# Layer-norm statistics on the Vector engine: ordering against residual writes, and a new derivation of the negated mean

A Trainium2 kernel in raw Bass, reviewed for correctness before it was run.

## The reference

~~~python
import numpy as np
import jax
import jax.numpy as jnp
def _softmax(x, axis=-1):
    return jax.nn.softmax(x, axis=axis)
def _gelu(x):
    return jax.nn.gelu(x, approximate=True)
def _silu(x):
    return jax.nn.silu(x)
def _sigmoid(x):
    return jax.nn.sigmoid(x)
def _layernorm(x, axis=-1, eps=1e-05):
    m = jnp.mean(x, axis=axis, keepdims=True)
    v = jnp.var(x, axis=axis, keepdims=True)
    return (x - m) / jnp.sqrt(v + eps)
def _scatter_add(tgt, idx, src, axis=0):
    return tgt.at[idx].add(src)
def _segment_sum(src, seg, n):
    return jax.ops.segment_sum(src, seg, n)
kernel_name = 'mk_macaron_d1_jaxref_r4_919c31'
def setup_inputs(seed: int=0):
    np.random.seed(seed)
    _w = jnp.asarray
    def _L0_attn_setup():
        import jax, jax.numpy as jnp
        import numpy as np
        THETA = 10000.0
        def _rope(x, cos, sin):
            xr = x.reshape(*x.shape[:-1], -1, 2)
            x0, x1 = (xr[..., 0], xr[..., 1])
            o0 = x0 * cos - x1 * sin
            o1 = x0 * sin + x1 * cos
            return jnp.stack([o0, o1], axis=-1).reshape(x.shape)
        key = jax.random.key(seed)
        ks = jax.random.split(key, 7)
        B, S, D = (4, 512, 256)
        sd = 1.0 / np.sqrt(D)
        return {'x': jax.random.normal(ks[0], (B, S, D), dtype=jnp.float32), 'wq_w': jax.random.normal(ks[1], (D, D), dtype=jnp.float32) * sd, 'wq_b': jax.random.normal(ks[2], (D,), dtype=jnp.float32) * 0.01, 'wk_w': jax.random.normal(ks[3], (D, D), dtype=jnp.float32) * sd, 'wk_b': jax.random.normal(ks[4], (D,), dtype=jnp.float32) * 0.01, 'wv_w': jax.random.normal(ks[5], (D, D), dtype=jnp.float32) * sd, 'wv_b': jax.random.normal(ks[6], (D,), dtype=jnp.float32) * 0.01}
    _L0_attn_in = _L0_attn_setup()
    def _L0_ffn_setup():
        import jax, jax.numpy as jnp
        import numpy as np
        DIM = 256
        HIDDEN = 768
        SCALE = 1.0 / 127.0
        def _dequant(w_int, dtype):
            return w_int.astype(dtype) * jnp.asarray(SCALE, dtype)
        key = jax.random.key(seed)
        k_x, k_g, k_u, k_d = jax.random.split(key, 4)
        x = jax.random.normal(k_x, (4, 512, DIM), dtype=jnp.float32)
        w_gate = jax.random.randint(k_g, (HIDDEN, DIM), -127, 128, dtype=jnp.int32)
        w_up = jax.random.randint(k_u, (HIDDEN, DIM), -127, 128, dtype=jnp.int32)
        w_down = jax.random.randint(k_d, (DIM, HIDDEN), -127, 128, dtype=jnp.int32)
        return {'x': x, 'w_gate': w_gate, 'w_up': w_up, 'w_down': w_down}
    _L0_ffn_in = _L0_ffn_setup()
    _d = {'L0_attn_x': _L0_attn_in['x'], 'L0_attn_wq_w': _L0_attn_in['wq_w'], 'L0_attn_wq_b': _L0_attn_in['wq_b'], 'L0_attn_wk_w': _L0_attn_in['wk_w'], 'L0_attn_wk_b': _L0_attn_in['wk_b'], 'L0_attn_wv_w': _L0_attn_in['wv_w'], 'L0_attn_wv_b': _L0_attn_in['wv_b'], 'L0_ffn_w_gate': _L0_ffn_in['w_gate'], 'L0_ffn_w_up': _L0_ffn_in['w_up'], 'L0_ffn_w_down': _L0_ffn_in['w_down']}
    _x0 = _d['L0_attn_x']
    _d['L0_attn_x'] = jax.random.normal(jax.random.fold_in(jax.random.key(seed), 1), (16, 512, 256), dtype=_x0.dtype)
    del _x0
    return _d
def reference(L0_attn_x, L0_attn_wq_w, L0_attn_wq_b, L0_attn_wk_w, L0_attn_wk_b, L0_attn_wv_w, L0_attn_wv_b, L0_ffn_w_gate, L0_ffn_w_up, L0_ffn_w_down):
    def _L0_attn_ref(x, wq_w, wq_b, wk_w, wk_b, wv_w, wv_b):
        import jax, jax.numpy as jnp
        import numpy as np
        THETA = 10000.0
        def _rope(x, cos, sin):
            xr = x.reshape(*x.shape[:-1], -1, 2)
            x0, x1 = (xr[..., 0], xr[..., 1])
            o0 = x0 * cos - x1 * sin
            o1 = x0 * sin + x1 * cos
            return jnp.stack([o0, o1], axis=-1).reshape(x.shape)
        B, S, D = x.shape
        q = jnp.einsum('bsd,ed->bse', x, wq_w) + wq_b
        k = jnp.einsum('bsd,ed->bse', x, wk_w) + wk_b
        v = jnp.einsum('bsd,ed->bse', x, wv_w) + wv_b
        inv_freq = 1.0 / THETA ** (jnp.arange(0, D, 2, dtype=jnp.float32) / D)
        ang = jnp.arange(S, dtype=jnp.float32)[:, None] * inv_freq[None, :]
        cos, sin = (jnp.cos(ang), jnp.sin(ang))
        q = _rope(q, cos, sin)
        k = _rope(k, cos, sin)
        scores = jnp.einsum('bqd,bkd->bqk', q, k) / jnp.sqrt(jnp.float32(D))
        probs = jax.nn.softmax(scores.astype(jnp.float32), axis=-1)
        return jnp.einsum('bqk,bkd->bqd', probs, v)
    def _L0_ffn_ref(x, w_gate, w_up, w_down):
        import jax, jax.numpy as jnp
        import numpy as np
        DIM = 256
        HIDDEN = 768
        SCALE = 1.0 / 127.0
        def _dequant(w_int, dtype):
            return w_int.astype(dtype) * jnp.asarray(SCALE, dtype)
        wg = _dequant(w_gate, x.dtype)
        wu = _dequant(w_up, x.dtype)
        wd = _dequant(w_down, x.dtype)
        gate = jnp.einsum('bsd,hd->bsh', x, wg)
        up = jnp.einsum('bsd,hd->bsh', x, wu)
        h = jax.nn.silu(gate) * up
        return jnp.einsum('bsh,dh->bsd', h, wd)
    x = L0_attn_x
    x = x + 0.5 * _L0_ffn_ref(_layernorm(x, axis=-1), L0_ffn_w_gate, L0_ffn_w_up, L0_ffn_w_down)
    x = x + _L0_attn_ref(_layernorm(x, axis=-1), L0_attn_wq_w, L0_attn_wq_b, L0_attn_wk_w, L0_attn_wk_b, L0_attn_wv_w, L0_attn_wv_b)
    x = x + 0.5 * _L0_ffn_ref(_layernorm(x, axis=-1), L0_ffn_w_gate, L0_ffn_w_up, L0_ffn_w_down)
    return x
_drawn_inputs = setup_inputs
def setup_inputs(seed=0):
    import zlib
    import numpy as np
    out = dict(_drawn_inputs(seed))
    spreads = {}
    factors = {'L0_attn_wq_w': 22.76,
     'L0_attn_wq_b': 200.0,
     'L0_attn_wk_w': 22.744,
     'L0_attn_wk_b': 200.0,
     'L0_attn_wv_w': 22.726,
     'L0_attn_wv_b': 200.0}
    for name, (base, spread) in spreads.items():
        noise = np.random.default_rng([zlib.crc32(name.encode()), seed]).standard_normal(out[name].shape)
        drawn = base * np.exp(spread * noise) if base else spread * noise
        out[name] = jnp.asarray(drawn.astype(out[name].dtype))
    for name, factor in factors.items():
        out[name] = (out[name] * factor).astype(out[name].dtype)
    return out
~~~

## The kernel before

This version failed with a data race:

~~~text
RaceCondition: Single-core race (core 0)
READ(mid) without proper synchronization with prior op WRITE(mid) which is DVE instruction #71, but this READ is only synchronized with DVE instructions through #69.
Prior Instruction I-1570 : DVE TensorScalarPtr wait:S[out_ready]>=4 out=[dt.float32@mid_set+768:[[3072, 128], [1, 256]]] in=[dt.float32@out_ps_set:[[512, 128], [1, 256]], 0.00000012204748818946457, dt.float32@x_first_set+768:[[1024, 128], [1, 256]]] op0=AluOpType.mult reverse0=False op1=AluOpType.add reverse1=False apply_transpose=False is_tensor_scalar_addr=False is_scalar_tensor_tensor=True is_tensor_tensor_scan=False negate_second_output=False  update:S[out_taken]++1
Current Instruction I-1573 : DVE BNStats out=[dt.float32@bn_set+18:[[24, 128], [1, 6]]] in=[dt.float32@mid_set+768:[[3072, 128], [1, 256]]]  update:S[bn_done]++1
~~~

~~~python
from contextlib import ExitStack
import numpy as np
import concourse.bass as bass
from concourse import mybir
F32 = mybir.dt.float32
F32R = mybir.dt.float32r
I32 = mybir.dt.int32
ALU = mybir.AluOpType
ACT = mybir.ActivationFunctionType
AX_X = mybir.AxisListType.X
P = 128
BATCHES, TOKENS, D = 16, 512, 256
HIDDEN = 768
TILES = TOKENS // P
DC = D // P
CHUNKS = HIDDEN // P
SLOTS = 2 * CHUNKS
EPS = 1e-5
THETA = 10000.0
WEIGHT_SCALE = 1.0 / 127.0
GATE, UP, DOWN = range(3)
Q, K, V = range(3)
FIRST, ATTEND, SECOND, SECOND_DOWN, AHEAD = "first", "attend", "second", "second_down", "ahead"
LAG = {AHEAD: -1, FIRST: 0, ATTEND: 1, SECOND: 2, SECOND_DOWN: 3}
START, STEADY, STEADY_END, END = -1, 4, 15, BATCHES + 3
ORDER = {
    "chunk": [(s, FIRST if s < CHUNKS else SECOND) for s in range(SLOTS)],
    "norm": [("n3a", SECOND), ("n3b", SECOND), ("n1a", AHEAD), ("n1b", AHEAD), ("n2a", FIRST), ("n2b", FIRST)],
    "turn": [("n2b", ATTEND), ("n3a", SECOND), ("n3b", SECOND), ("n1a", AHEAD), ("p0", ATTEND),
             ("p1", ATTEND), ("n1b", AHEAD), ("p2", ATTEND), ("p3", ATTEND), ("n2a", FIRST)],
    "out": [(f"second{t}", SECOND_DOWN) for t in range(TILES)]
    + [(name, stage) for t in range(TILES) for name, stage in ((f"attend{t}", ATTEND), (f"first{t}", FIRST))],
}
def active(stage, i):
    return 0 <= i - LAG[stage] < BATCHES
class Step:
    def __init__(self, i, r=None):
        self.i, self.r = i, r
    def has(self, stage):
        return active(stage, self.i)
    def start(self, kind):
        n = sum(active(stage, j) for j in range(START, self.i) for _, stage in ORDER[kind])
        return n if self.r is None else self.r * len(ORDER[kind]) + n
    def before(self, kind, use):
        names = [name for name, _ in ORDER[kind]]
        return self.start(kind) + sum(active(stage, self.i) for _, stage in ORDER[kind][:names.index(use)])
    def after(self, kind, use):
        stage = dict(ORDER[kind])[use]
        return self.before(kind, use) + active(stage, self.i)
    def times(self, stage, per, k):
        n = per * (self.i - LAG[stage]) + k
        return n if self.r is None else self.r * per + n
def reuse(eng, sem, value):
    if not isinstance(value, int) or value > 0:
        eng.wait_ge(sem, value)
def build(nc, x, wq, bq, wk, bk, wv, bv, w_gate, w_up, w_down, rope, out):
    with ExitStack() as ctx:
        def sb(name, shape, dt=F32):
            return ctx.enter_context(nc.sbuf_tensor(name, shape, dt))
        def bank(name):
            return ctx.enter_context(nc.psum_tensor(name, [P, 512], F32))
        def sem(name):
            return ctx.enter_context(nc.semaphore(name))
        ffn_hi, ffn_lo = sb("ffn_hi", [P, 3, DC * HIDDEN], F32R), sb("ffn_lo", [P, 3, DC * HIDDEN], F32R)
        qkv_hi, qkv_lo = sb("qkv_hi", [P, 3, DC * D], F32R), sb("qkv_lo", [P, 3, DC * D], F32R)
        rope_sb = sb("rope_sb", [P, 2, TOKENS])
        ident = sb("ident", [P, P])
        ones = sb("ones", [P, P])
        ones_r = sb("ones_r", [2, P], F32R)
        qk_bias = sb("qk_bias", [P, 2, DC])
        v_bias = sb("v_bias", [2, D])
        v_bias_lo = sb("v_bias_lo", [1, D], F32R)
        v_bias_parts = sb("v_bias_parts", [2, D], F32R)
        minus_half = sb("minus_half", [P, 2])
        lo_squares = sb("lo_squares", [P, 3])
        lo_total = sb("lo_total", [P, 1])
        wide_flag = sb("wide_flag", [1, 1], I32)
        x_in = sb("x_in", [P, TILES, D])
        x_first = sb("x_first", [P, TILES, D])
        mid = sb("mid", [P, 3, TILES, D])
        x_attend, x_norm3, x_second = (mid[:, n] for n in range(3))
        xn = sb("xn", [P, 2, 2, D])
        bn = sb("bn", [P, 2, 2, 6])
        mean_var = sb("mean_var", [P, 2, 2, 2])
        var_eps, minus_mean = sb("var_eps", [P, 2, 2]), sb("minus_mean", [P, 2, 2])
        rstd, shift = sb("rstd", [P, 2, 2]), sb("shift", [P, 2, 2])
        xt_hi = {n: sb(f"xt_hi{n}", [P, DC, TOKENS], F32R) for n in (1, 2, 3)}
        xt_lo = {n: sb(f"xt_lo{n}", [P, DC, TOKENS], F32R) for n in (1, 2, 3)}
        gated = sb("gated", [P, 2, TOKENS])
        hid = sb("hid", [P, 3, TOKENS])
        hid_hi = {f: sb(f"hid_hi_{f}", [P, CHUNKS, TOKENS], F32R) for f in (FIRST, SECOND)}
        hid_lo = {f: sb(f"hid_lo_{f}", [P, CHUNKS, TOKENS], F32R) for f in (FIRST, SECOND)}
        turned_qk = sb("turned_qk", [P, 2, DC, TOKENS])
        cross = sb("cross", [P, DC, TOKENS])
        qk_hi, qk_lo = sb("qk_hi", [P, 2, DC, TOKENS], F32R), sb("qk_lo", [P, 2, DC, TOKENS], F32R)
        v_hi, v_lo = sb("v_hi", [P, TILES, D], F32R), sb("v_lo", [P, TILES, D], F32R)
        minus_max, exp_bias = sb("minus_max", [P, TILES]), sb("exp_bias", [P, TILES])
        prob_sum, prob_inv = sb("prob_sum", [P, TILES]), sb("prob_inv", [P, TILES])
        prob = sb("prob", [P, 2, TOKENS])
        pt_hi, pt_lo = sb("pt_hi", [P, TILES, P], F32R), sb("pt_lo", [P, TILES, P], F32R)
        raw = {
            GATE: mid[:].rearrange("p n t d -> p (n t d)")[:, 0:CHUNKS * D],
            UP: mid[:].rearrange("p n t d -> p (n t d)")[:, CHUNKS * D:2 * CHUNKS * D],
            DOWN: turned_qk[:].rearrange("p n c t -> p (n c t)")[:, 0:DC * HIDDEN],
        }
        raw_qkv = {
            Q: cross[:].rearrange("p c t -> p (c t)")[:, 0:DC * D],
            K: cross[:].rearrange("p c t -> p (c t)")[:, DC * D:2 * DC * D],
            V: turned_qk[:].rearrange("p n c t -> p (n c t)")[:, DC * HIDDEN:DC * HIDDEN + DC * D],
        }
        gate_ps, up_ps = [bank("gate_ps0"), bank("gate_ps1")], [bank("up_ps0"), bank("up_ps1")]
        att_ps = [bank("att_ps0"), bank("att_ps1")]
        turn_ps, out_ps = bank("turn_ps"), bank("out_ps")
        setup_ps = [*gate_ps, *up_ps, *att_ps]
        w_loaded = [sem(f"w_loaded{n}") for n in range(6)]
        const_loaded, made, cast, setup_turned, setup_hi, setup_lo = (
            sem(n) for n in ("const_loaded", "made", "cast", "setup_turned", "setup_hi", "setup_lo"))
        bias_split, bias_placed, squared, total_ready, total_copied, flag_ready = (
            sem(n) for n in ("bias_split", "bias_placed", "squared", "total_ready", "total_copied", "flag_ready"))
        x_loaded, x_first_copied, x_second_copied, stored = (
            sem(n) for n in ("x_loaded", "x_first_copied", "x_second_copied", "stored"))
        bn_done, aggregated, spread_ready, rstd_ready, shift_ready, normed = (
            sem(n) for n in ("bn_done", "aggregated", "spread_ready", "rstd_ready", "shift_ready", "normed"))
        turned, turned_hi, turned_lo = sem("turned"), sem("turned_hi"), sem("turned_lo")
        gate_ready, up_ready, tanh_ready, silu_ready, hid_ready, hid_hi_ready, hid_lo_ready = (
            sem(n) for n in ("gate_ready", "up_ready", "tanh_ready", "silu_ready", "hid_ready", "hid_hi_ready", "hid_lo_ready"))
        out_ready, out_taken = sem("out_ready"), sem("out_taken")
        qk_ready, qk_taken, rotated, qk_hi_ready, qk_lo_ready = (
            sem(n) for n in ("qk_ready", "qk_taken", "rotated", "qk_hi_ready", "qk_lo_ready"))
        v_ready, v_hi_ready, v_lo_ready = sem("v_ready"), sem("v_hi_ready"), sem("v_lo_ready")
        score_ready, max_ready, bias_ready, exp_ready, inv_ready = (
            sem(n) for n in ("score_ready", "max_ready", "bias_ready", "exp_ready", "inv_ready"))
        gate_blocks = [raw[GATE].rearrange("p (h d) -> p h d", d=D)[:, h, c * P:(c + 1) * P]
                       for c in range(DC) for h in range(CHUNKS)]
        up_blocks = [raw[UP].rearrange("p (h d) -> p h d", d=D)[:, h, c * P:(c + 1) * P]
                     for c in range(DC) for h in range(CHUNKS)]
        down_blocks = [raw[DOWN].rearrange("p (c q h) -> p c h q", c=DC, h=CHUNKS)[:, c, h, :]
                       for h in range(CHUNKS) for c in range(DC)]
        qkv_blocks = {w: [raw_qkv[w].rearrange("p (c d) -> p c d", c=DC)[:, c, dc * P:(dc + 1) * P]
                          for dc in range(DC) for c in range(DC)] for w in (Q, K, V)}
        groups = []
        for n, blocks in ((GATE, gate_blocks), (UP, up_blocks), (DOWN, down_blocks)):
            for g in range(0, len(blocks), 4):
                groups.append((n, blocks[g:g + 4], ffn_hi[:, n, g * P:(g + 4) * P], ffn_lo[:, n, g * P:(g + 4) * P]))
        for w in (Q, K, V):
            groups.append((3 + w, qkv_blocks[w], qkv_hi[:, w, :], qkv_lo[:, w, :]))
        GROUPS = len(groups)
        norm_source = {"n1": x_in, "n2": x_attend, "n3": x_norm3}
        half = {"a": 0, "b": 1}
        def turned_x(parts, name):
            h = half[name[2]]
            return parts[int(name[1])][:, :, h * 2 * P:(h + 1) * 2 * P]
        def chunk_stage(s):
            return FIRST if s < CHUNKS else SECOND
        def run(eng, iteration, steady_end=STEADY_END):
            for i in range(START, STEADY):
                iteration(Step(i))
            with eng.Fori(0, steady_end - STEADY) as r:
                iteration(Step(STEADY, r))
            for i in range(steady_end, END):
                iteration(Step(i))
        block = ctx.enter_context(nc.Block())
        @block.sync
        def _(sp):
            sp.dma_start(raw[GATE].bitcast(I32), w_gate.rearrange("(p h) d -> p (h d)", h=CHUNKS)).then_inc(w_loaded[GATE], 16)
            sp.dma_start(raw[UP].bitcast(I32), w_up.rearrange("(p h) d -> p (h d)", h=CHUNKS)).then_inc(w_loaded[UP], 16)
            sp.dma_start(x_in[:], x[0].rearrange("(p t) d -> p t d", t=TILES)).then_inc(x_loaded, 16)
            sp.dma_start(raw[DOWN].bitcast(I32).rearrange("p (c n) -> p c n", c=DC),
                         w_down.rearrange("(c p) n -> p c n", p=P)).then_inc(w_loaded[DOWN], 16)
            sp.wait_ge(bias_split, 2)
            sp.dma_start(v_bias_parts[1:2, :].bitcast(F32), v_bias_lo[0:1, :].bitcast(F32)).then_inc(bias_placed, 16)
            def batch(s, stage, later=0):
                n = s.i - LAG[stage] + later
                return n if s.r is None else sp.snap(s.r + n)
            def iteration(s):
                if s.has(SECOND_DOWN):
                    finished = out[batch(s, SECOND_DOWN)].rearrange("(p t) d -> p t d", t=TILES)
                    sp.wait_ge(out_taken, s.after("out", "second3"))
                    sp.dma_start(finished, x_second).then_inc(stored, 16)
                if s.has(SECOND):
                    if s.has(SECOND_DOWN):
                        sp.wait_ge(stored, s.times(SECOND_DOWN, 16, 16))
                    else:
                        sp.wait_ge(normed, s.after("norm", "n3b"))
                    sp.dma_start(x_second, x_norm3).then_inc(x_second_copied, 16)
                if s.has(AHEAD):
                    if s.has(FIRST):
                        sp.wait_ge(out_taken, s.after("out", "first3"))
                    else:
                        sp.wait_ge(normed, s.after("norm", "n1b"))
                    sp.dma_start(x_first[:], x_in[:]).then_inc(x_first_copied, 16)
                if active(AHEAD, s.i + 1):
                    coming = x[batch(s, AHEAD, 1)].rearrange("(p t) d -> p t d", t=TILES)
                    sp.wait_ge(x_first_copied, s.times(AHEAD, 16, 16))
                    sp.dma_start(x_in[:], coming).then_inc(x_loaded, 16)
            run(sp, iteration, STEADY_END - 1)
            sp.wait_ge(stored, 16 * BATCHES)
        @block.gpsimd
        def _(pool):
            pool.memset(ident[:], 0.0).then_inc(made, 1)
            pool.memset(ones[:], 1.0).then_inc(made, 1)
            pool.memset(minus_half[:], -0.5).then_inc(made, 1)
            pool.wait_ge(made, 1)
            pool.affine_select(out=ident[:], in_=ident[:], compare_op=ALU.not_equal, fill=1.0,
                               base=0, pattern=[[-1, P]], channel_multiplier=1).then_inc(made, 1)
            def inverse_std(s, name):
                h = half[name[2]]
                n = s.before("norm", name)
                pool.wait_ge(spread_ready, (n + 1) * 2)
                nc.gpsimd.tensor_tensor(rstd[:, h], var_eps[:, h], minus_half[:], ALU.pow).then_inc(rstd_ready, 1)
                pool.wait_ge(rstd_ready, n + 1)
                nc.gpsimd.tensor_tensor(shift[:, h], minus_mean[:, h], rstd[:, h], ALU.mult).then_inc(shift_ready, 1)
            def hidden_lo(s, slot):
                n = s.before("chunk", slot)
                f = chunk_stage(slot)
                pool.wait_ge(hid_hi_ready, n + 1)
                nc.gpsimd.tensor_tensor(hid_lo[f][:, slot % CHUNKS], hid[:, slot % 3],
                                        hid_hi[f][:, slot % CHUNKS].bitcast(F32), ALU.subtract).then_inc(hid_lo_ready, 1)
            def rotate(s, w):
                pool.wait_ge(qk_taken, s.times(ATTEND, 2, w + 1))
                nc.gpsimd.tensor_tensor(turned_qk[:, w, 0], turned_qk[:, w, 0], cross[:, 0], ALU.subtract)
                nc.gpsimd.tensor_tensor(turned_qk[:, w, 1], turned_qk[:, w, 1], cross[:, 1], ALU.add).then_inc(rotated, 1)
            def rotated_lo(s, w):
                pool.wait_ge(qk_hi_ready, s.times(ATTEND, 2, w + 1))
                nc.gpsimd.tensor_tensor(qk_lo[:, w], turned_qk[:, w], qk_hi[:, w].bitcast(F32),
                                        ALU.subtract).then_inc(qk_lo_ready, 1)
            def iteration(s):
                for slot in range(SLOTS):
                    if slot == 2 and s.has(ATTEND):
                        rotated_lo(s, Q)
                    if slot == 3 and s.has(ATTEND):
                        rotated_lo(s, K)
                    for at, name, stage in ((0, "n3a", SECOND), (2, "n3b", SECOND), (5, "n1a", AHEAD),
                                            (7, "n1b", AHEAD), (9, "n2a", FIRST), (11, "n2b", FIRST)):
                        if at == slot and s.has(stage):
                            inverse_std(s, name)
                    if s.has(chunk_stage(slot)):
                        hidden_lo(s, slot)
                    if slot == 1 and s.has(ATTEND):
                        rotate(s, Q)
                    if slot == 2 and s.has(ATTEND):
                        rotate(s, K)
            run(pool, iteration)
        @block.scalar
        def _(act):
            for w, weight in ((Q, wq), (K, wk)):
                act.dma_start(raw_qkv[w], weight.rearrange("(p c) d -> p (c d)", c=DC)).then_inc(w_loaded[3 + w], 16)
            act.dma_start(raw_qkv[V].rearrange("p (c d) -> p c d", c=DC),
                          wv.rearrange("(c p) d -> p c d", p=P)).then_inc(w_loaded[3 + V], 16)
            act.dma_start(rope_sb[:], rope.rearrange("n p t -> p n t")).then_inc(const_loaded, 16)
            for w, bias in ((Q, bq), (K, bk)):
                act.dma_start(qk_bias[:, w], bias.rearrange("(p c) -> p c", c=DC)).then_inc(const_loaded, 16)
            for row in range(2):
                act.dma_start(v_bias[row:row + 1, :], bv.rearrange("(a d) -> a d", a=1)).then_inc(const_loaded, 16)
            for g, (_, _, hi, _) in enumerate(groups):
                act.wait_ge(setup_turned, g + 1)
                nc.scalar.activation(hi, setup_ps[g % len(setup_ps)][:], ACT.Copy).then_inc(setup_hi, 1)
            act.wait_ge(setup_lo, GROUPS)
            for n, scratch in ((GATE, raw[GATE]), (UP, raw[UP]), (DOWN, raw[DOWN])):
                nc.scalar.activation(scratch, ffn_lo[:, n].bitcast(F32), ACT.Square,
                                     accum_out=lo_squares[:, n:n + 1]).then_inc(squared, 1)
            def normalise(s, name):
                n = s.before("norm", name)
                h = half[name[2]]
                act.wait_ge(shift_ready, n + 1)
                before = {"n3a": s.start("turn"), "n3b": s.after("turn", "n2b"), "n1a": s.after("turn", "n3a"),
                          "n1b": s.after("turn", "n3b"), "n2a": s.after("turn", "n1a"), "n2b": s.after("turn", "n1b")}[name]
                reuse(act, turned, before)
                for u in range(2):
                    last = nc.scalar.activation(xn[:, h, u], norm_source[name[:2]][:, 2 * h + u], ACT.Identity,
                                                bias=shift[:, h, u:u + 1], scale=rstd[:, h, u:u + 1])
                last.then_inc(normed, 1)
            def norm_hi(s, name):
                act.wait_ge(turned, s.before("turn", name) + 1)
                if name[:2] == "n1":
                    reuse(act, up_ready, s.after("chunk", CHUNKS - 1))
                elif name == "n2a":
                    reuse(act, v_ready, s.times(FIRST, 2, 0))
                elif name == "n3a":
                    reuse(act, up_ready, s.start("chunk"))
                nc.scalar.activation(turned_x(xt_hi, name), turn_ps[:].rearrange("p (c t) -> p c t", c=DC),
                                     ACT.Copy).then_inc(turned_hi, 1)
            def tanh(s, slot):
                act.wait_ge(gate_ready, s.before("chunk", slot) + 1)
                nc.scalar.activation(gated[:, slot % 2], gate_ps[slot % 2][:], ACT.Tanh,
                                     scale=0.5 * WEIGHT_SCALE).then_inc(tanh_ready, 1)
            def hidden_hi(s, slot):
                f = chunk_stage(slot)
                act.wait_ge(hid_ready, s.before("chunk", slot) + 1)
                if slot == 0:
                    reuse(act, out_ready, s.start("out"))
                if slot == CHUNKS:
                    reuse(act, out_ready, s.after("out", "second3"))
                nc.scalar.activation(hid_hi[f][:, slot % CHUNKS], hid[:, slot % 3], ACT.Copy).then_inc(hid_hi_ready, 1)
            def rotated_hi(s, w):
                act.wait_ge(rotated, s.times(ATTEND, 2, w + 1))
                nc.scalar.activation(qk_hi[:, w], turned_qk[:, w], ACT.Copy).then_inc(qk_hi_ready, 1)
            def values_hi(s, pair):
                if pair == 0:
                    reuse(act, out_ready, s.start("out"))
                act.wait_ge(v_ready, s.times(ATTEND, 2, pair + 1))
                nc.scalar.activation(v_hi[:, 2 * pair:2 * pair + 2], att_ps[pair][:].rearrange("p (u d) -> p u d", u=2),
                                     ACT.Copy).then_inc(v_hi_ready, 1)
            def exponent(s, t):
                reuse(act, turned, s.start("turn") if t < 2 else s.after("turn", f"p{t - 2}"))
                act.wait_ge(bias_ready, s.times(ATTEND, TILES, t + 1))
                nc.scalar.activation(prob[:, t % 2], att_ps[t % 2][:], ACT.Exp, bias=exp_bias[:, t:t + 1],
                                     scale=D ** -0.5, accum_out=prob_sum[:, t:t + 1]).then_inc(exp_ready, 1)
            def prob_hi(s, t):
                act.wait_ge(turned, s.before("turn", f"p{t}") + 1)
                reuse(act, out_ready, s.start("out") if t == 0 else s.after("out", f"attend{t - 1}"))
                nc.scalar.activation(pt_hi[:], turn_ps[:].rearrange("p (k q) -> p k q", k=TILES),
                                     ACT.Copy).then_inc(turned_hi, 1)
            def iteration(s):
                attend = s.has(ATTEND)
                for slot in range(SLOTS):
                    if s.has(chunk_stage(slot)):
                        tanh(s, slot)
                    for at, name, stage in ((0, "n2b", ATTEND), (1, "n3a", SECOND), (3, "n3b", SECOND),
                                            (6, "n1a", AHEAD), (8, "n1b", AHEAD), (10, "n2a", FIRST)):
                        if at == slot and s.has(stage):
                            norm_hi(s, name)
                    if attend and slot == 2:
                        rotated_hi(s, Q)
                    if attend and slot == 3:
                        rotated_hi(s, K)
                        values_hi(s, 0)
                        values_hi(s, 1)
                    if attend and 5 <= slot < 5 + TILES:
                        exponent(s, slot - 5)
                    if attend and 6 <= slot < 6 + TILES:
                        prob_hi(s, slot - 6)
                    if s.has(chunk_stage(slot)):
                        hidden_hi(s, slot)
                    for at, name, stage in ((0, "n3a", SECOND), (2, "n3b", SECOND), (5, "n1a", AHEAD),
                                            (7, "n1b", AHEAD), (9, "n2a", FIRST), (11, "n2b", FIRST)):
                        if at == slot and s.has(stage):
                            normalise(s, name)
            run(act, iteration)
        @block.vector
        def _(dve):
            for n in (GATE, UP, DOWN):
                dve.wait_ge(w_loaded[n], 16)
                nc.vector.tensor_copy(raw[n], raw[n].bitcast(I32)).then_inc(cast, 1)
            dve.wait_ge(made, 4)
            nc.vector.tensor_copy(ones_r[:], ones[0:2, :]).then_inc(bias_split, 1)
            dve.wait_ge(const_loaded, 16 * 5)
            nc.vector.tensor_copy(v_bias_parts[0:1, :], v_bias[0:1, :]).then_inc(cast, 1)
            dve.wait_ge(cast, 4)
            nc.vector.tensor_tensor(v_bias_lo[0:1, :], v_bias[0:1, :], v_bias_parts[0:1, :].bitcast(F32),
                                    ALU.subtract).then_inc(bias_split, 1)
            for g, (_, _, hi, lo) in enumerate(groups):
                dve.wait_ge(setup_hi, g + 1)
                nc.vector.tensor_tensor(lo, setup_ps[g % len(setup_ps)][:], hi.bitcast(F32), ALU.subtract).then_inc(setup_lo, 1)
            dve.wait_ge(squared, 3)
            nc.vector.tensor_reduce(lo_total[:], lo_squares[:], AX_X, ALU.add).then_inc(total_ready, 1)
            dve.wait_ge(total_copied, 1)
            nc.vector.tensor_scalar(wide_flag[:], out_ps[0:1, 0:1], 1.0, None, ALU.min).then_inc(flag_ready, 1)
            def statistics(s, name):
                n = s.before("norm", name)
                h = half[name[2]]
                if name == "n1a":
                    dve.wait_ge(x_loaded, s.times(AHEAD, 16, 16))
                reuse(dve, normed, n - 1)
                for u in range(2):
                    last = nc.vector.bn_stats(bn[:, h, u], norm_source[name[:2]][:, 2 * h + u])
                last.then_inc(bn_done, 1)
                dve.wait_ge(made, 4)
                dve.wait_ge(bn_done, n + 1)
                for u in range(2):
                    last = nc.vector.bn_aggr(mean_var[:, h, u], bn[:, h, u])
                last.then_inc(aggregated, 1)
                dve.wait_ge(aggregated, n + 1)
                nc.vector.tensor_scalar(var_eps[:, h], mean_var[:, h, :, 1], EPS, None, ALU.add).then_inc(spread_ready, 1)
                nc.vector.tensor_scalar(minus_mean[:, h], mean_var[:, h, :, 0], -1.0, None, ALU.mult).then_inc(spread_ready, 1)
            def norm_lo(s, name):
                dve.wait_ge(turned_hi, s.before("turn", name) + 1)
                nc.vector.tensor_tensor(turned_x(xt_lo, name), turn_ps[:].rearrange("p (c t) -> p c t", c=DC),
                                        turned_x(xt_hi, name).bitcast(F32), ALU.subtract).then_inc(turned_lo, 1)
            def hidden(s, slot):
                n = s.before("chunk", slot)
                dve.wait_ge(tanh_ready, n + 1)
                nc.vector.scalar_tensor_tensor(gated[:, slot % 2], gated[:, slot % 2], 1.0, gate_ps[slot % 2][:],
                                               ALU.add, ALU.mult).then_inc(silu_ready, 1)
                dve.wait_ge(silu_ready, n + 1)
                dve.wait_ge(up_ready, n + 1)
                reuse(dve, hid_lo_ready, n - 2)
                nc.vector.tensor_tensor(hid[:, slot % 3], gated[:, slot % 2], up_ps[slot % 2][:],
                                        ALU.mult).then_inc(hid_ready, 1)
            def rope_products(s, w):
                dve.wait_ge(qk_ready, s.times(ATTEND, 2, w + 1))
                if w == K:
                    dve.wait_ge(rotated, s.times(ATTEND, 2, 1))
                cos, sin = rope_sb[:, 0], rope_sb[:, 1]
                for ps, c, table, product in ((att_ps[0], 0, cos, turned_qk[:, w, 0]), (att_ps[0], 0, sin, turned_qk[:, w, 1]),
                                              (att_ps[1], 1, sin, cross[:, 0]), (att_ps[1], 1, cos, cross[:, 1])):
                    last = nc.vector.scalar_tensor_tensor(product, ps[:], qk_bias[:, w, c:c + 1], table, ALU.add, ALU.mult)
                last.then_inc(qk_taken, 1)
            def values_lo(s, pair):
                dve.wait_ge(v_hi_ready, s.times(ATTEND, 2, pair + 1))
                nc.vector.tensor_tensor(v_lo[:, 2 * pair:2 * pair + 2], att_ps[pair][:].rearrange("p (u d) -> p u d", u=2),
                                        v_hi[:, 2 * pair:2 * pair + 2].bitcast(F32), ALU.subtract).then_inc(v_lo_ready, 1)
            def row_max(s, t):
                dve.wait_ge(score_ready, s.times(ATTEND, TILES, t + 1))
                nc.vector.tensor_reduce(minus_max[:, t:t + 1], att_ps[t % 2][:], AX_X, ALU.max,
                                        negate=True).then_inc(max_ready, 1)
                dve.wait_ge(max_ready, s.times(ATTEND, TILES, t + 1))
                nc.vector.tensor_scalar(exp_bias[:, t:t + 1], minus_max[:, t:t + 1], D ** -0.5, None,
                                        ALU.mult).then_inc(bias_ready, 1)
            def prob_lo(s, t):
                dve.wait_ge(turned_hi, s.before("turn", f"p{t}") + 1)
                nc.vector.tensor_tensor(pt_lo[:], turn_ps[:].rearrange("p (k q) -> p k q", k=TILES),
                                        pt_hi[:].bitcast(F32), ALU.subtract).then_inc(turned_lo, 1)
                nc.vector.reciprocal(prob_inv[:, t:t + 1], prob_sum[:, t:t + 1]).then_inc(inv_ready, 1)
            def attended(s, t):
                dve.wait_ge(out_ready, s.before("out", f"attend{t}") + 1)
                dve.wait_ge(inv_ready, s.times(ATTEND, TILES, t + 1))
                if t == 0:
                    reuse(dve, x_second_copied, s.times(ATTEND, 16, 0))
                nc.vector.scalar_tensor_tensor(x_norm3[:, t], out_ps[:, 0:D], prob_inv[:, t:t + 1], x_attend[:, t],
                                               ALU.mult, ALU.add).then_inc(out_taken, 1)
            def fed(s, stage, t, name, source, target):
                dve.wait_ge(out_ready, s.before("out", f"{name}{t}") + 1)
                if t == 0 and stage == FIRST:
                    dve.wait_ge(x_first_copied, s.times(FIRST, 16, 16))
                if t == 0 and stage == SECOND_DOWN:
                    dve.wait_ge(x_second_copied, s.times(SECOND_DOWN, 16, 16))
                nc.vector.scalar_tensor_tensor(target[:, t], out_ps[:, 0:D], 0.25 * WEIGHT_SCALE ** 3, source[:, t],
                                               ALU.mult, ALU.add).then_inc(out_taken, 1)
            def iteration(s):
                attend = s.has(ATTEND)
                for slot in range(SLOTS):
                    if s.has(chunk_stage(slot)):
                        hidden(s, slot)
                    for at, name, stage in ((0, "n2b", ATTEND), (1, "n3a", SECOND), (3, "n3b", SECOND),
                                            (6, "n1a", AHEAD), (8, "n1b", AHEAD), (10, "n2a", FIRST)):
                        if at == slot and s.has(stage):
                            norm_lo(s, name)
                    if attend and slot == 1:
                        rope_products(s, Q)
                    if attend and slot == 2:
                        rope_products(s, K)
                    if attend and slot == 3:
                        values_lo(s, 0)
                        values_lo(s, 1)
                    if s.has(SECOND_DOWN) and 1 <= slot < 1 + TILES:
                        fed(s, SECOND_DOWN, slot - 1, "second", x_second, x_second)
                    if attend and 7 <= slot < 7 + TILES:
                        attended(s, slot - 7)
                    if attend and 5 <= slot < 5 + TILES:
                        row_max(s, slot - 5)
                    if attend and 6 <= slot < 6 + TILES:
                        prob_lo(s, slot - 6)
                    if s.has(FIRST) and 7 <= slot < 7 + TILES:
                        fed(s, FIRST, slot - 7, "first", x_first, x_attend)
                    for at, name, stage in ((0, "n3a", SECOND), (2, "n3b", SECOND), (5, "n1a", AHEAD),
                                            (7, "n1b", AHEAD), (9, "n2a", FIRST), (11, "n2b", FIRST)):
                        if at == slot and s.has(stage):
                            statistics(s, name)
            run(dve, iteration)
        @block.tensor
        def _(pe):
            pe.wait_ge(made, 4)
            for g, (weight, blocks, _, _) in enumerate(groups):
                if weight < 3:
                    pe.wait_ge(cast, weight + 1)
                else:
                    pe.wait_ge(w_loaded[weight], 16)
                reuse(pe, setup_lo, g - len(setup_ps) + 1)
                for n, b in enumerate(blocks):
                    last = nc.tensor.transpose(setup_ps[g % len(setup_ps)][:, n * P:(n + 1) * P], b, ident[:])
                last.then_inc(setup_turned, 1)
            pe.wait_ge(total_ready, 1)
            nc.tensor.matmul(out_ps[0:1, 0:1], lo_total[:], ones[:, 0:1], start=True, stop=True).then_inc(total_copied, 1)
            pe.wait_ge(bias_split, 2)
            pe.wait_ge(bias_placed, 16)
            pe.wait_ge(const_loaded, 16 * 5)
            pe.wait_ge(flag_ready, 1)
            wide = pe.value_load(wide_flag[0:1, 0:1], min_val=0, max_val=1)
            def products(out, terms):
                for n, (lhs_t, rhs) in enumerate(terms):
                    last = nc.tensor.matmul(out, lhs_t, rhs, start=(n == 0), stop=(n == len(terms) - 1))
                return last
            def program(ffn_passes):
                def norm_turn(s, name):
                    h = half[name[2]]
                    pe.wait_ge(normed, s.start("norm") if name == "n2b" else s.after("norm", name))
                    reuse(pe, turned_lo, s.before("turn", name))
                    for u in range(2):
                        for c in range(DC):
                            last = nc.tensor.transpose(turn_ps[:, c * 2 * P + u * P:c * 2 * P + (u + 1) * P],
                                                       xn[:, h, u, c * P:(c + 1) * P], ident[:])
                    last.then_inc(turned, 1)
                def chunk(s, slot):
                    n = s.before("chunk", slot)
                    h = slot % CHUNKS
                    norm = 1 if slot < CHUNKS else 3
                    if h == 0:
                        pe.wait_ge(turned_lo, s.start("turn") if norm == 1 else s.after("turn", "n3b"))
                    reuse(pe, hid_ready, n - 1)
                    for w, ps, ready in ((GATE, gate_ps, gate_ready), (UP, up_ps, up_ready)):
                        terms = []
                        for c in range(DC):
                            hi, lo = (part[:, w, c * HIDDEN + h * P:c * HIDDEN + (h + 1) * P] for part in (ffn_hi, ffn_lo))
                            terms += [(hi, xt_hi[norm][:, c]), (hi, xt_lo[norm][:, c]), (lo, xt_hi[norm][:, c])][:ffn_passes]
                        products(ps[slot % 2][:], terms).then_inc(ready, 1)
                def down(s, f, name, t, chunks_done):
                    if t == 0:
                        pe.wait_ge(hid_lo_ready, chunks_done)
                    reuse(pe, out_taken, s.before("out", f"{name}{t}"))
                    terms = []
                    for h in range(CHUNKS):
                        hi, lo = (part[f][:, h, t * P:(t + 1) * P] for part in (hid_hi, hid_lo))
                        w_hi, w_lo = (part[:, DOWN, h * D:(h + 1) * D] for part in (ffn_hi, ffn_lo))
                        terms += [(hi, w_hi), (lo, w_hi), (hi, w_lo)][:ffn_passes]
                    products(out_ps[:, 0:D], terms).then_inc(out_ready, 1)
                def project(s, w):
                    if w == Q:
                        pe.wait_ge(turned_lo, s.after("turn", "n2b"))
                        reuse(pe, exp_ready, s.times(ATTEND, TILES, 0))
                    else:
                        pe.wait_ge(qk_taken, s.times(ATTEND, 2, 1))
                    for c in range(DC):
                        terms = []
                        for dc in range(DC):
                            hi, lo = (part[:, w, (dc * DC + c) * P:(dc * DC + c + 1) * P] for part in (qkv_hi, qkv_lo))
                            terms += [(hi, xt_hi[2][:, dc]), (hi, xt_lo[2][:, dc]), (lo, xt_hi[2][:, dc])]
                        last = products(att_ps[c][:], terms)
                    last.then_inc(qk_ready, 1)
                def values(s, pair):
                    pe.wait_ge(qk_taken, s.times(ATTEND, 2, 2))
                    for u in range(2):
                        at = (2 * pair + u) * P
                        terms = [(ones_r[:], v_bias_parts[:])]
                        for dc in range(DC):
                            hi, lo = (part[:, V, dc * D:(dc + 1) * D] for part in (qkv_hi, qkv_lo))
                            x_hi, x_lo = xt_hi[2][:, dc, at:at + P], xt_lo[2][:, dc, at:at + P]
                            terms += [(x_hi, hi), (x_hi, lo), (x_lo, hi)]
                        last = products(att_ps[pair][:, u * D:(u + 1) * D], terms)
                    last.then_inc(v_ready, 1)
                def scores(s, t):
                    if t == 0:
                        pe.wait_ge(qk_lo_ready, s.times(ATTEND, 2, 2))
                    if t < 2:
                        pe.wait_ge(v_lo_ready, s.times(ATTEND, 2, t + 1))
                    else:
                        pe.wait_ge(exp_ready, s.times(ATTEND, TILES, t - 1))
                    terms = []
                    for c in range(DC):
                        q_hi, q_lo = (part[:, Q, c, t * P:(t + 1) * P] for part in (qk_hi, qk_lo))
                        terms += [(q_hi, qk_hi[:, K, c]), (q_hi, qk_lo[:, K, c]), (q_lo, qk_hi[:, K, c])]
                    products(att_ps[t % 2][:], terms).then_inc(score_ready, 1)
                def prob_turn(s, t):
                    pe.wait_ge(exp_ready, s.times(ATTEND, TILES, t + 1))
                    reuse(pe, turned_lo, s.before("turn", f"p{t}"))
                    for k in range(TILES):
                        last = nc.tensor.transpose(turn_ps[:, k * P:(k + 1) * P], prob[:, t % 2, k * P:(k + 1) * P], ident[:])
                    last.then_inc(turned, 1)
                def weigh(s, t):
                    pe.wait_ge(turned_lo, s.after("turn", f"p{t}"))
                    reuse(pe, out_taken, s.before("out", f"attend{t}"))
                    terms = []
                    for k in range(TILES):
                        terms += [(pt_hi[:, k], v_hi[:, k]), (pt_hi[:, k], v_lo[:, k]), (pt_lo[:, k], v_hi[:, k])]
                    products(out_ps[:, 0:D], terms).then_inc(out_ready, 1)
                def iteration(s):
                    attend = s.has(ATTEND)
                    for slot in range(SLOTS):
                        if s.has(chunk_stage(slot)):
                            chunk(s, slot)
                        for at, name, stage in ((0, "n2b", ATTEND), (1, "n3a", SECOND), (3, "n3b", SECOND),
                                                (6, "n1a", AHEAD), (8, "n1b", AHEAD), (10, "n2a", FIRST)):
                            if at == slot and s.has(stage):
                                norm_turn(s, name)
                        if attend and slot == 1:
                            project(s, Q)
                        if attend and slot == 2:
                            project(s, K)
                        if attend and slot == 3:
                            values(s, 0)
                            values(s, 1)
                        if s.has(SECOND_DOWN) and 1 <= slot < 1 + TILES:
                            down(s, SECOND, "second", slot - 1, s.start("chunk"))
                        if attend and 7 <= slot < 7 + TILES:
                            weigh(s, slot - 7)
                        if attend and 5 <= slot < 5 + TILES:
                            scores(s, slot - 5)
                        if attend and 6 <= slot < 6 + TILES:
                            prob_turn(s, slot - 6)
                        if s.has(FIRST) and 7 <= slot < 7 + TILES:
                            down(s, FIRST, "first", slot - 7, s.after("chunk", CHUNKS - 1))
                run(pe, iteration)
            with pe.If(wide > 0):
                program(3)
            with pe.Else():
                program(2)
def rope_tables():
    inv_freq = (1.0 / np.float32(THETA) ** (np.arange(0, D, 2, dtype=np.float32) / np.float32(D))).astype(np.float32)
    token = np.arange(TOKENS).reshape(P, TILES).T.reshape(-1).astype(np.float32)
    angle = inv_freq[:, None] * token[None, :]
    return np.stack([np.cos(angle), np.sin(angle)]).astype(np.float32)
INPUTS = ["L0_attn_x", "L0_attn_wq_w", "L0_attn_wq_b", "L0_attn_wk_w", "L0_attn_wk_b", "L0_attn_wv_w",
          "L0_attn_wv_b", "L0_ffn_w_gate", "L0_ffn_w_up", "L0_ffn_w_down"]
def kernel(**inputs):
    import concourse.bacc as bacc
    from concourse.bass_utils import run_bass_kernel_spmd
    nc = bacc.Bacc("TRN2", target_bir_lowering=False, num_devices=1)
    arrays = {name: np.ascontiguousarray(inputs[name]) for name in INPUTS}
    arrays["rope"] = rope_tables()
    args = [nc.dram_tensor(f"in_{name}", a.shape, mybir.dt.from_np(a.dtype), kind="ExternalInput").ap()
            for name, a in arrays.items()]
    out = nc.dram_tensor("out", (BATCHES, TOKENS, D), F32, kind="ExternalOutput").ap()
    build(nc, *args, out)
    result = run_bass_kernel_spmd(nc, [{f"in_{name}": a for name, a in arrays.items()}], core_ids=[0])
    return result.results[0]["out"]
~~~

## The change

The kernel pipelines FFN, attention and FFN over sixteen batches with hand-placed semaphores. This change makes the layer-norm statistics steps `n2a`, `n2b` and `n3a` wait on `out_taken` until the Vector-engine writes of the residual rows they read have completed. It also takes the negated mean directly from the two half-means that `bn_stats` produces, summing them negated into `minus_twice` and halving, so `bn_aggr` is needed only for the variance. A redundant wait on `made` is dropped.

~~~diff
--- before.py
+++ after.py
@@ -82,8 +82,9 @@
         xn = sb("xn", [P, 2, 2, D])
         bn = sb("bn", [P, 2, 2, 6])
         mean_var = sb("mean_var", [P, 2, 2, 2])
         var_eps, minus_mean = sb("var_eps", [P, 2, 2]), sb("minus_mean", [P, 2, 2])
+        minus_twice = sb("minus_twice", [P, 2, 2])
         rstd, shift = sb("rstd", [P, 2, 2]), sb("shift", [P, 2, 2])
         xt_hi = {n: sb(f"xt_hi{n}", [P, DC, TOKENS], F32R) for n in (1, 2, 3)}
         xt_lo = {n: sb(f"xt_lo{n}", [P, DC, TOKENS], F32R) for n in (1, 2, 3)}
         gated = sb("gated", [P, 2, TOKENS])
@@ -120,8 +121,9 @@
         x_loaded, x_first_copied, x_second_copied, stored = (
             sem(n) for n in ("x_loaded", "x_first_copied", "x_second_copied", "stored"))
         bn_done, aggregated, spread_ready, rstd_ready, shift_ready, normed = (
             sem(n) for n in ("bn_done", "aggregated", "spread_ready", "rstd_ready", "shift_ready", "normed"))
+        twice_ready = sem("twice_ready")
         turned, turned_hi, turned_lo = sem("turned"), sem("turned_hi"), sem("turned_lo")
         gate_ready, up_ready, tanh_ready, silu_ready, hid_ready, hid_hi_ready, hid_lo_ready = (
             sem(n) for n in ("gate_ready", "up_ready", "tanh_ready", "silu_ready", "hid_ready", "hid_hi_ready", "hid_lo_ready"))
         out_ready, out_taken = sem("out_ready"), sem("out_taken")
@@ -360,20 +362,26 @@
                 n = s.before("norm", name)
                 h = half[name[2]]
                 if name == "n1a":
                     dve.wait_ge(x_loaded, s.times(AHEAD, 16, 16))
+                elif name == "n3a":
+                    dve.wait_ge(out_taken, s.start("out"))
+                elif name in ("n2a", "n2b"):
+                    dve.wait_ge(out_taken, s.after("out", "first1" if name == "n2a" else "first3"))
                 reuse(dve, normed, n - 1)
                 for u in range(2):
                     last = nc.vector.bn_stats(bn[:, h, u], norm_source[name[:2]][:, 2 * h + u])
                 last.then_inc(bn_done, 1)
-                dve.wait_ge(made, 4)
                 dve.wait_ge(bn_done, n + 1)
+                nc.vector.scalar_tensor_tensor(minus_twice[:, h], bn[:, h, :, 1], -1.0, bn[:, h, :, 4],
+                                               ALU.mult, ALU.subtract).then_inc(twice_ready, 1)
                 for u in range(2):
                     last = nc.vector.bn_aggr(mean_var[:, h, u], bn[:, h, u])
                 last.then_inc(aggregated, 1)
                 dve.wait_ge(aggregated, n + 1)
                 nc.vector.tensor_scalar(var_eps[:, h], mean_var[:, h, :, 1], EPS, None, ALU.add).then_inc(spread_ready, 1)
-                nc.vector.tensor_scalar(minus_mean[:, h], mean_var[:, h, :, 0], -1.0, None, ALU.mult).then_inc(spread_ready, 1)
+                dve.wait_ge(twice_ready, n + 1)
+                nc.vector.tensor_scalar(minus_mean[:, h], minus_twice[:, h], 0.5, None, ALU.mult).then_inc(spread_ready, 1)
             def norm_lo(s, name):
                 dve.wait_ge(turned_hi, s.before("turn", name) + 1)
                 nc.vector.tensor_tensor(turned_x(xt_lo, name), turn_ps[:].rearrange("p (c t) -> p c t", c=DC),
                                         turned_x(xt_hi, name).bitcast(F32), ALU.subtract).then_inc(turned_lo, 1)
~~~

## The check

The check is the build for the chip, then a run in the instruction-level simulator with its race detector on. The run must end, and the outputs must be finite and agree with the reference within bounds. The ways it can end:

A. it passes
B. a data race: two accesses to the same memory (SBUF, PSUM or DRAM) that nothing orders, a PSUM bank conflict among them
C. a semaphore race: a wait that different increments can meet, or an increment or clear that is not ordered with a wait and can change what the wait sees
D. deadlock or hang: instructions wait on each other for ever, whether the build finds the cycle, the simulator stops, or the run times out
E. NaN or inf turns up in an output or on the way
F. wrong values: finite, but they differ from the reference by more than the check allows
G. a read of memory that was never written or still holds another tile's data, or an access out of bounds
H. the build refuses the kernel: no space, an operand or instruction that the hardware rules do not allow, or a check of the builder such as low-precision accumulation
I. the chip stops the program with an error

## The review, before the run

**The reported race.** The detector wants a semaphore even between two Vector instructions. `n2b` read `x_attend[:, 3]` right after `fed` wrote it.
- `n2b` now waits `s.after("out", "first3")`. At i=0 that is 4, which is exactly the four `first` increments. In steady trips it covers all twelve.
- `n2a` reads tiles 0 and 1 and waits for `first1` (2 at i=0).
- `n3a` waits `s.start("out")`, which covers every `attended` of the previous trip (12 at its first use, i=2). `n3b` inherits that wait.
- `n1a` and `n1b` read `x_in` behind `x_loaded`.

DVE issues `second0..3` in slots 1–4, then `attend t` and `first t` in slots 7–10. This matches `ORDER["out"]`. At slots 9, 11 and 0 every awaited increment comes from an earlier DVE instruction, so these waits cannot deadlock.

**`minus_twice`.** It is written after `bn_done >= n+1` and read after `twice_ready >= n+1`, with one increment per call. Reuse of the same half is two norms later. There `reuse(dve, normed, n - 1)` implies normalise n-2, hence its `shift_ready` and both `spread_ready` increments, so the old readers of `bn` and `minus_twice` are finished. `spread_ready` still rises by 2 per norm, matching `(n + 1) * 2`.

**Dropped `made` wait.** DVE already waits `made >= 4` in setup. Pool's read of `minus_half` therefore stays ordered through `spread_ready`.

**Stages the failing run never reached (i >= 1).**
- `x_norm3`: `attended` waits `x_second_copied >= 16(i-1)`, which is the copy made in the same trip. ACT's `n3b` read is covered by `norm_lo`'s `turned_hi` wait at slot 3.
- `x_second`: the store waits for `second3`, the copy waits for `stored`, and `fed` waits for the copy at 16(i-2).
- `x_attend[:, t]`: `attended` reads it, then `fed` FIRST overwrites it. PE's `down` waits for `out_taken` from that `attended`, so the overwrite is ordered.
- `x_in`: the reload waits for `x_first_copied`, which waits for `first3`. DVE slot 8 has by then seen `n1b` turned.
- `cross`, `turned_qk`: K products wait for `rotated`. The next batch's Q projection waits for all `exp_ready`, which follows `qk_lo_ready`. `rotated_lo` gets its same-Pool ordering through ACT.
- `att_ps`: Q projection, K projection, values and scores are separated by `qk_taken`, `v_lo_ready` and `exp_ready`. ACT and DVE never read one bank unordered.
- `turn_ps`, `out_ps`: gated by `turned_lo` and `out_taken`.
- `xn`: the table in `normalise` names the previous user of the half, including the drain trips i=15 to 17 where `n1` or `n2` is absent.
- `hid`, `gate_ps`, `up_ps`: 6 or 12 chunks per trip keep slot mod 3 and mod 2 aligned with the running count.
- `pt_hi`, `pt_lo`: `out_ready` after `attend{t-1}` orders reuse.

Tracing slots 0–11 engine by engine found no cycle. In slot 7, `weigh(0)`, `attended(0)`, `scores(2)`, `row_max(2)`, `exponent(2)` and `prob_turn(1)` each depend only on earlier steps.

**Space.** SBUF sums to about 211,800 bytes per partition, against roughly 212,992 usable per the Trainium skill's "SBUF — State Buffer" page. The new tile adds 16 bytes before padding. It is tight but fits, since the previous version built.

**Numerics.** `0.25 * WEIGHT_SCALE ** 3` matches the tanh form of silu, the half residual and three dequantisations. The RoPE even/odd split and token permutation agree with the table. The score scale of 1/16 is exact, and three-term hi/lo products keep the sharp softmax close to fp32.

The mean assumes `bn_stats` emits count, mean and scaled variance for the even elements, then the same for the odd, so columns 1 and 4 are the half-means. With 128 elements each, `0.5 * (-(m_e) - m_o)` is exactly the negated mean.

**Least trusted place.** The column layout assumed by `bn[:, h, :, 1]` and `bn[:, h, :, 4]`, since nothing in the code shows it. After that come the later pipeline stages, which the detector has not yet seen.

Chances: A 80%, B 7%, C 1%, D 2%, E 1%, F 6%, G 1%, H 2%, I 0%.

Forecast: A

## The result

The version passed the check.

## Why

**The earlier run decides the main point.** The report names a write at `mid_set+768` after `wait:S[out_ready]>=4` and a `BNStats` writing `bn_set+18`.
- Offset 768 is `x_attend[:, 3]`, and 18 is `bn[:, 1, 1]`, so the pair is `fed` for `first3` and `n2b` with `u=1`.
- At i=0 the out count starts at 0 and `first0..2` make 3. The wait value `before + 1` is therefore 4, which places the pair in trip i=0.

**Why tile 3 and not the others.** PE's `down` runs `reuse(pe, out_taken, s.before("out", f"{name}{t}"))`. The `out_ready` wait of the next `fed` therefore already shows that the previous one finished.
- `first3` is the last out use of the trip, so nothing follows it.
- At i=0 slots 10 and 11 hold no `hidden` step either. The DVE instruction just before `first3` is `norm_lo` for `n2a`. Its `turned_hi` wait leads back to that norm's last `spread_ready` increment, which fits "only synchronized with DVE instructions through #69".

**What closes it.** `dve.wait_ge(out_taken, s.after("out", "first1" if name == "n2a" else "first3"))` asks for 4 at i=0, and only `first3` brings the count to 4. Naming `first2` for `n2b` would ask for 3 and leave the same race. From i=4 the start is 32 + 12r and the wait 44 + 12r.

**Why the waits do not hang.** DVE alone increments `out_taken`, so each wait must follow its increment in DVE's own stream.
- `n2a` stands in slot 9, after `first1` (slot 8) and before `first3` (slot 10). Had `n2a` waited for `first3`, DVE would have waited for an increment behind it.
- `n3a` in slot 0 uses `s.start("out")`, which counts earlier trips only. `second3` comes in slot 4, so a wait on it there would hang in the same way.

**The new buffer.** `minus_twice[:, h]` is written after `dve.wait_ge(bn_done, n + 1)` and read after `dve.wait_ge(twice_ready, n + 1)`. Each call adds one to `twice_ready` and still two to `spread_ready`, as Pool's `(n + 1) * 2` needs. The same half returns two norms later, after `reuse(dve, normed, n - 1)`, which follows the old readers through Pool and ACT.

**The numbers.** `bn[:, h, :, 1]` times -1 minus `bn[:, h, :, 4]`, then times 0.5, gives the negated mean if those columns are the means of two halves of 128 elements. The pass agrees with that. Under the layout that the review assumes, a neighbouring column would put a count or a scaled variance into `shift`; that is not run.

**The rest of the pipeline.** The earlier run stopped in trip i=0. This run is the first shown to exercise attention, the second FFN, the loop and the drain trips under the detector. It found nothing.

**What the evidence does not settle.**
- No run leaves out one added wait. By the PE chain above, those on `n2a` and `n3a` look redundant. So does the one on `twice_ready`, because the `aggregated` wait follows a later DVE instruction. None of this was run.
- No run keeps the old mean from `bn_aggr` with the race closed, so whether it would have met the bounds is open.
- PE holds two programs, chosen by `wide`. Which one executed is not shown.

## On a chip

A simulator pass leaves open whether the chip's F32R rounding gives the hi/lo split the same precision, and whether its `bn_stats` has the same column layout; nothing shown settles either. The Trainium skill's "ScalarE: Activation LUTs" measures `exp` off by up to 165 ULP on trn2 for inputs in [1, 2), and nothing here shows how the simulator models that. The same-engine hazard itself is real there: "VectorE: DVE Perf Modes" reports stale reads between two consecutive Vector instructions with no semaphore. It also reports that one Vector instruction in between removed them, and here the `bn_stats` with `u=0` lies between `first3` and the reported read, so the page does not show that this pair would read stale data.

## The review in hindsight

The forecast was right. The deciding step was to lay DVE's slots beside `ORDER["out"]`: `first3` is issued in slot 10 and `n2b` in slot 11, the wait value is 4 at i=0, and every awaited increment comes from an earlier instruction of the same stream. That closed the race and the hang together.

It went on to the stages that the failed run never reached, which is where a second fault could have been hiding, and tied most of the buffers it lists to a semaphore.

Two small flaws remain. It treated the waits of `n2a` and `n3a` like the one on `n2b`, although `reuse(pe, out_taken, s.before("out", f"{name}{t}"))` already ordered those tiles. That same line explains why the report named tile 3 only. It also called `0.5 * (-(m_e) - m_o)` "exactly the negated mean", which holds algebraically, while the fp32 sum is rounded.

Its least trusted place, columns 1 and 4 of `bn`, was a fair choice, since no line of the kernel states that layout.

## What to carry to other kernels

When a detector reports one tile of a repeated hand-off, ask what ordered the other tiles. Here the wait before each later write covered the write before it, and the last write of trip i=0 needed a wait of its own. When an engine waits on a semaphore that only it increments, put wait and increment in that engine's code order before trusting the count. After a race is closed, trace the stages behind it again, because the earlier run stopped before them.
